# Separate load semaphore for the identity table, and a shorter softmax-denominator path for the last item's attention output

A Trainium2 kernel in raw Bass, reviewed for correctness before it was run.

## The reference

~~~python
import numpy as np
import jax
import jax.numpy as jnp
def _softmax(x, axis=-1):
    return jax.nn.softmax(x, axis=axis)
def _gelu(x):
    return jax.nn.gelu(x, approximate=True)
def _silu(x):
    return jax.nn.silu(x)
def _sigmoid(x):
    return jax.nn.sigmoid(x)
def _layernorm(x, axis=-1, eps=1e-05):
    m = jnp.mean(x, axis=axis, keepdims=True)
    v = jnp.var(x, axis=axis, keepdims=True)
    return (x - m) / jnp.sqrt(v + eps)
def _scatter_add(tgt, idx, src, axis=0):
    return tgt.at[idx].add(src)
def _segment_sum(src, seg, n):
    return jax.ops.segment_sum(src, seg, n)
kernel_name = 'mk_hybrid_d1_jaxref_r8_ac3e63'
def setup_inputs(seed: int=0):
    np.random.seed(seed)
    _w = jnp.asarray
    def _L0_attn_a_setup():
        import jax, jax.numpy as jnp
        import numpy as np
        D_MODEL = 128
        N_HEADS = 16
        HEAD_DIM = D_MODEL // N_HEADS
        SCALE = HEAD_DIM ** (-0.5)
        def apply_rotary(x):
            seq_len = x.shape[-2]
            freqs = 10000.0 ** (jnp.arange(0, HEAD_DIM, 2.0, dtype=jnp.float32) / HEAD_DIM)
            t = jnp.arange(seq_len, dtype=jnp.float32)
            angles = t[:, None] * freqs[None, :]
            sin = jnp.sin(angles)[None, None]
            cos = jnp.cos(angles)[None, None]
            x1, x2 = (x[..., ::2], x[..., 1::2])
            return jnp.concatenate([x1 * cos - x2 * sin, x2 * cos + x1 * sin], axis=-1)
        key = jax.random.key(seed)
        ks = jax.random.split(key, 5)
        B, T = (2, 256)
        std = D_MODEL ** (-0.5)
        return {'x': jax.random.normal(ks[0], (B, T, D_MODEL), dtype=jnp.float32), 'qkv_w': jax.random.normal(ks[1], (D_MODEL, 3 * D_MODEL), dtype=jnp.float32) * std, 'qkv_b': jnp.zeros((3 * D_MODEL,), dtype=jnp.float32), 'out_w': jax.random.normal(ks[2], (D_MODEL, D_MODEL), dtype=jnp.float32) * std, 'out_b': jnp.zeros((D_MODEL,), dtype=jnp.float32)}
    _L0_attn_a_in = _L0_attn_a_setup()
    def _L0_attn_b_setup():
        import jax, jax.numpy as jnp
        import numpy as np
        D_MODEL = 128
        N_HEADS = 16
        HEAD_DIM = D_MODEL // N_HEADS
        SCALE = HEAD_DIM ** (-0.5)
        def apply_rotary(x):
            seq_len = x.shape[-2]
            freqs = 10000.0 ** (jnp.arange(0, HEAD_DIM, 2.0, dtype=jnp.float32) / HEAD_DIM)
            t = jnp.arange(seq_len, dtype=jnp.float32)
            angles = t[:, None] * freqs[None, :]
            sin = jnp.sin(angles)[None, None]
            cos = jnp.cos(angles)[None, None]
            x1, x2 = (x[..., ::2], x[..., 1::2])
            return jnp.concatenate([x1 * cos - x2 * sin, x2 * cos + x1 * sin], axis=-1)
        key = jax.random.key(seed)
        ks = jax.random.split(key, 5)
        B, T = (2, 256)
        std = D_MODEL ** (-0.5)
        return {'x': jax.random.normal(ks[0], (B, T, D_MODEL), dtype=jnp.float32), 'qkv_w': jax.random.normal(ks[1], (D_MODEL, 3 * D_MODEL), dtype=jnp.float32) * std, 'qkv_b': jnp.zeros((3 * D_MODEL,), dtype=jnp.float32), 'out_w': jax.random.normal(ks[2], (D_MODEL, D_MODEL), dtype=jnp.float32) * std, 'out_b': jnp.zeros((D_MODEL,), dtype=jnp.float32)}
    _L0_attn_b_in = _L0_attn_b_setup()
    def _L0_ffn_setup():
        import jax, jax.numpy as jnp
        import numpy as np
        B, S, H, F, G = (8, 256, 128, 512, 128)
        EPS = 1e-05
        def _dequant(q, scales, g):
            K, N = q.shape
            w = (q.astype(jnp.float32) - 128.0).reshape(K // g, g, N) * scales[:, None, :]
            return w.reshape(K, N)
        key = jax.random.key(seed)
        ks = jax.random.split(key, 8)
        x = jax.random.normal(ks[0], (B, S, H), dtype=jnp.float32)
        ln_gamma = jnp.ones((H,), jnp.float32)
        ln_beta = jnp.zeros((H,), jnp.float32)
        fc1_q = jax.random.randint(ks[1], (H, F), 0, 32, dtype=jnp.int32)
        fc2_q = jax.random.randint(ks[2], (F, H), 0, 32, dtype=jnp.int32)
        fc1_scales = jax.random.uniform(ks[3], (H // G, F), jnp.float32) * 0.02 + 0.001
        fc2_scales = jax.random.uniform(ks[4], (F // G, H), jnp.float32) * 0.02 + 0.001
        fc1_bias = jax.random.normal(ks[5], (F,), jnp.float32) * 0.02
        fc2_bias = jax.random.normal(ks[6], (H,), jnp.float32) * 0.02
        return {'x': x, 'ln_gamma': ln_gamma, 'ln_beta': ln_beta, 'fc1_q': fc1_q, 'fc1_scales': fc1_scales, 'fc1_bias': fc1_bias, 'fc2_q': fc2_q, 'fc2_scales': fc2_scales, 'fc2_bias': fc2_bias}
    _L0_ffn_in = _L0_ffn_setup()
    _d = {'L0_attn_a_x': _L0_attn_a_in['x'], 'L0_attn_a_qkv_w': _L0_attn_a_in['qkv_w'], 'L0_attn_a_qkv_b': _L0_attn_a_in['qkv_b'], 'L0_attn_a_out_w': _L0_attn_a_in['out_w'], 'L0_attn_a_out_b': _L0_attn_a_in['out_b'], 'L0_attn_b_qkv_w': _L0_attn_b_in['qkv_w'], 'L0_attn_b_qkv_b': _L0_attn_b_in['qkv_b'], 'L0_attn_b_out_w': _L0_attn_b_in['out_w'], 'L0_attn_b_out_b': _L0_attn_b_in['out_b'], 'L0_ffn_ln_gamma': _L0_ffn_in['ln_gamma'], 'L0_ffn_ln_beta': _L0_ffn_in['ln_beta'], 'L0_ffn_fc1_q': _L0_ffn_in['fc1_q'], 'L0_ffn_fc1_scales': _L0_ffn_in['fc1_scales'], 'L0_ffn_fc1_bias': _L0_ffn_in['fc1_bias'], 'L0_ffn_fc2_q': _L0_ffn_in['fc2_q'], 'L0_ffn_fc2_scales': _L0_ffn_in['fc2_scales'], 'L0_ffn_fc2_bias': _L0_ffn_in['fc2_bias']}
    _x0 = _d['L0_attn_a_x']
    _d['L0_attn_a_x'] = jax.random.normal(jax.random.fold_in(jax.random.key(seed), 1), (16, 512, 128), dtype=_x0.dtype)
    del _x0
    return _d
def reference(L0_attn_a_x, L0_attn_a_qkv_w, L0_attn_a_qkv_b, L0_attn_a_out_w, L0_attn_a_out_b, L0_attn_b_qkv_w, L0_attn_b_qkv_b, L0_attn_b_out_w, L0_attn_b_out_b, L0_ffn_ln_gamma, L0_ffn_ln_beta, L0_ffn_fc1_q, L0_ffn_fc1_scales, L0_ffn_fc1_bias, L0_ffn_fc2_q, L0_ffn_fc2_scales, L0_ffn_fc2_bias):
    def _L0_attn_a_ref(x, qkv_w, qkv_b, out_w, out_b):
        import jax, jax.numpy as jnp
        import numpy as np
        D_MODEL = 128
        N_HEADS = 16
        HEAD_DIM = D_MODEL // N_HEADS
        SCALE = HEAD_DIM ** (-0.5)
        def apply_rotary(x):
            seq_len = x.shape[-2]
            freqs = 10000.0 ** (jnp.arange(0, HEAD_DIM, 2.0, dtype=jnp.float32) / HEAD_DIM)
            t = jnp.arange(seq_len, dtype=jnp.float32)
            angles = t[:, None] * freqs[None, :]
            sin = jnp.sin(angles)[None, None]
            cos = jnp.cos(angles)[None, None]
            x1, x2 = (x[..., ::2], x[..., 1::2])
            return jnp.concatenate([x1 * cos - x2 * sin, x2 * cos + x1 * sin], axis=-1)
        B, T, D = x.shape
        qkv = x @ qkv_w + qkv_b
        q, k, v = jnp.split(qkv, 3, axis=-1)
        def to_heads(a):
            return a.reshape(B, T, N_HEADS, HEAD_DIM).transpose(0, 2, 1, 3)
        q, k, v = (to_heads(q), to_heads(k), to_heads(v))
        q = apply_rotary(q)
        k = apply_rotary(k)
        scores = jnp.einsum('bhqd,bhkd->bhqk', q, k) * SCALE
        weights = jax.nn.softmax(scores, axis=-1)
        attn = jnp.einsum('bhqk,bhkd->bhqd', weights, v)
        attn = attn.transpose(0, 2, 1, 3).reshape(B, T, D)
        return attn @ out_w + out_b
    def _L0_attn_b_ref(x, qkv_w, qkv_b, out_w, out_b):
        import jax, jax.numpy as jnp
        import numpy as np
        D_MODEL = 128
        N_HEADS = 16
        HEAD_DIM = D_MODEL // N_HEADS
        SCALE = HEAD_DIM ** (-0.5)
        def apply_rotary(x):
            seq_len = x.shape[-2]
            freqs = 10000.0 ** (jnp.arange(0, HEAD_DIM, 2.0, dtype=jnp.float32) / HEAD_DIM)
            t = jnp.arange(seq_len, dtype=jnp.float32)
            angles = t[:, None] * freqs[None, :]
            sin = jnp.sin(angles)[None, None]
            cos = jnp.cos(angles)[None, None]
            x1, x2 = (x[..., ::2], x[..., 1::2])
            return jnp.concatenate([x1 * cos - x2 * sin, x2 * cos + x1 * sin], axis=-1)
        B, T, D = x.shape
        qkv = x @ qkv_w + qkv_b
        q, k, v = jnp.split(qkv, 3, axis=-1)
        def to_heads(a):
            return a.reshape(B, T, N_HEADS, HEAD_DIM).transpose(0, 2, 1, 3)
        q, k, v = (to_heads(q), to_heads(k), to_heads(v))
        q = apply_rotary(q)
        k = apply_rotary(k)
        scores = jnp.einsum('bhqd,bhkd->bhqk', q, k) * SCALE
        weights = jax.nn.softmax(scores, axis=-1)
        attn = jnp.einsum('bhqk,bhkd->bhqd', weights, v)
        attn = attn.transpose(0, 2, 1, 3).reshape(B, T, D)
        return attn @ out_w + out_b
    def _L0_ffn_ref(x, ln_gamma, ln_beta, fc1_q, fc1_scales, fc1_bias, fc2_q, fc2_scales, fc2_bias):
        import jax, jax.numpy as jnp
        import numpy as np
        B, S, H, F, G = (8, 256, 128, 512, 128)
        EPS = 1e-05
        def _dequant(q, scales, g):
            K, N = q.shape
            w = (q.astype(jnp.float32) - 128.0).reshape(K // g, g, N) * scales[:, None, :]
            return w.reshape(K, N)
        residual = x
        mu = jnp.mean(x, axis=-1, keepdims=True)
        var = jnp.mean(jnp.square(x - mu), axis=-1, keepdims=True)
        h = (x - mu) * jax.lax.rsqrt(var + EPS) * ln_gamma + ln_beta
        hf = h.reshape(-1, H)
        w1 = _dequant(fc1_q, fc1_scales, G)
        y = hf @ w1 + fc1_bias
        y = jax.nn.silu(y)
        w2 = _dequant(fc2_q, fc2_scales, G)
        z = y @ w2 + fc2_bias
        return residual + 0.5 * z.reshape(residual.shape)
    x = L0_attn_a_x
    x = x + _L0_attn_a_ref(_layernorm(x, axis=-1), L0_attn_a_qkv_w, L0_attn_a_qkv_b, L0_attn_a_out_w, L0_attn_a_out_b)
    x = x + _L0_ffn_ref(_layernorm(x, axis=-1), L0_ffn_ln_gamma, L0_ffn_ln_beta, L0_ffn_fc1_q, L0_ffn_fc1_scales, L0_ffn_fc1_bias, L0_ffn_fc2_q, L0_ffn_fc2_scales, L0_ffn_fc2_bias)
    x = x + _L0_attn_b_ref(_layernorm(x, axis=-1), L0_attn_b_qkv_w, L0_attn_b_qkv_b, L0_attn_b_out_w, L0_attn_b_out_b)
    x = x + _L0_ffn_ref(_layernorm(x, axis=-1), L0_ffn_ln_gamma, L0_ffn_ln_beta, L0_ffn_fc1_q, L0_ffn_fc1_scales, L0_ffn_fc1_bias, L0_ffn_fc2_q, L0_ffn_fc2_scales, L0_ffn_fc2_bias)
    return x
_drawn_inputs = setup_inputs
def setup_inputs(seed=0):
    import zlib
    import numpy as np
    out = dict(_drawn_inputs(seed))
    spreads = {'L0_attn_a_qkv_b': (0.0, 0.1),
     'L0_attn_a_out_b': (0.0, 0.1),
     'L0_attn_b_qkv_b': (0.0, 0.8),
     'L0_attn_b_out_b': (0.0, 0.8),
     'L0_ffn_ln_gamma': (1.0, 0.2),
     'L0_ffn_ln_beta': (0.0, 0.1)}
    factors = {'L0_attn_b_qkv_w': 8.0,
     'L0_attn_b_out_w': 8.0,
     'L0_ffn_fc1_bias': 8.0,
     'L0_ffn_fc2_bias': 8.0}
    for name, (base, spread) in spreads.items():
        noise = np.random.default_rng([zlib.crc32(name.encode()), seed]).standard_normal(out[name].shape)
        drawn = base * np.exp(spread * noise) if base else spread * noise
        out[name] = jnp.asarray(drawn.astype(out[name].dtype))
    for name, factor in factors.items():
        out[name] = (out[name] * factor).astype(out[name].dtype)
    return out
~~~

## The kernel before

This version passed the check below.

Parts that the change does not touch are left out, as marked.

~~~python
from contextlib import ExitStack
import concourse.bass as bass
from concourse import mybir
from concourse.alu_op_type import AluOpType as ALU
F32 = mybir.dt.float32
BF16 = mybir.dt.bfloat16
I32 = mybir.dt.int32
ACT = mybir.ActivationFunctionType
AX_X = mybir.AxisListType.X
P = 128
BATCH, TOK, D = 16, 512, 128
HEADS, HD = 16, 8
FF = 512
LAYERS = 2
ITEMS = LAYERS * BATCH
R = TOK // P
QUADS = 4
FC = FF // P
UNITS = HEADS * R
SLOTS = QUADS * R
QK_ROWS = 8
MAX_ROW = 7
VCOLS = 32
SCALE = HD ** -0.5
EPS = 1e-5
RING = 3
HALVES_SWAPPED = [p ^ (HD // 2) for p in range(32)]
PBUF = 4
def per_row(bias):
    return bias.rearrange("u (o n) -> u o n", o=1).to_broadcast([P, R, D])
def wait_past(eng, sem, value):
    if not isinstance(value, int) or value > 0:
        eng.wait_ge(sem, value)
def pass_alone(eng, passed):
    eng.sem_inc(passed, 1)
def ring_before(i):
    return i - RING if i >= RING else [63, 61, 62][i] - UNITS
def stages(T):
    return dict(ln=0 <= T + 3 < ITEMS, proj=0 <= T + 2 < ITEMS, mx=0 <= T + 1 < ITEMS,
                attn=0 <= T < ITEMS, out=0 <= T - 1 < ITEMS, ffn=0 <= T - 2 < ITEMS, next_attn=0 <= T + 1 < ITEMS, next_ln=0 <= T + 4 < ITEMS, first_ln=T + 3 == 0, first_proj=T + 2 == 0)
STEADY = dict(ln=True, proj=True, mx=True, attn=True, out=True, ffn=True, next_attn=True, next_ln=True, first_ln=False, first_proj=False)
HT_SLOT, XT_SLOT, FC1_SLOTS, QK_SLOTS, OUT_SLOT, FC2_SLOTS, V_SLOT = 1, 0, [5, 6, 7, 8], [3, 4], 9, [10, 11], 14
MAXT_SLOTS = [13, 2]
O_SLOTS = [5, 9, 13, 1]
PART_SLOTS = [(0, 0, 7), (1, 0, 9), (1, 1, 10)]
Q_PART2_SLOT = 8
LOOP_FROM, LOOP_TO = 4, 28
FIRST, LAST = -3, ITEMS + 1
TAIL = ITEMS - 3
def run_bodies(eng, body, before={}):
    for T in range(FIRST, LOOP_FROM):
        if T in before:
            before[T]()
        body(T, T % 2, stages(T))
    with eng.Fori(LOOP_FROM // 2, LOOP_TO // 2) as u:
        body(2 * u, 0, STEADY)
        body(2 * u + 1, 1, STEADY)
    for T in range(LOOP_TO, LAST + 1):
        body(T, T % 2, stages(T))
def hybrid_layers(nc, x, w_attn, b_qk, b_v, b_out, gamma, beta, fc1_q, fc1_s, fc1_b, fc2_q, fc2_s, fc2_b,
                  cos_t, sin_t, ident_t, out):
    with ExitStack() as ctx:
        def sb(name, shape, dt=F32):
            return ctx.enter_context(nc.sbuf_tensor(name, shape, dt))
        def ps(name, shape, dt=F32):
            return ctx.enter_context(nc.psum_tensor(name, shape, dt))
        def sem(name):
            return ctx.enter_context(nc.semaphore(name))
        hidden = nc.dram_tensor("hidden", (BATCH, P, R * D), F32, kind="Internal").ap()
        qk_dram = nc.dram_tensor("qk_dram", (2, P, QK_ROWS, TOK), BF16, kind="Internal").ap()
        o_dram = nc.dram_tensor("o_dram", (QUADS, 4, VCOLS, TOK), F32, kind="Internal").ap()
        l_dram = nc.dram_tensor("l_dram", (P, TOK // HD), F32, kind="Internal").ap()
# ... lines 73 to 132 left out
        LN_IN, LN_A, LN_B = range(3)
        stats = sb("stats", [P, 3, R, 6])
        mean_var = sb("mean_var", [P, 3, R, 2])
        var_eps = sb("var_eps", [P, 3, R])
        rstd = sb("rstd", [P, 3, R])
        s_bank = [ps(f"s_bank{i}", [P, TOK]) for i in range(RING)]
        t_bank = [ps(f"t_bank{i}", [P, TOK]) for i in range(RING)]
        o_bank = ps("o_bank", [P, TOK])
        misc = ps("misc", [P, TOK])
        misc_bf = misc[:, 0:TOK // 2].bitcast(BF16)
        def exp_bank(i, on):
            return t_bank[i % RING] if on["mx"] else (t_bank + [s_bank[0]])[i % (RING + 1)]
        def tail_fc1_bank(c):
            return s_bank[1 + c % 2]
        tables_loaded = sem("tables_loaded")
        const_loaded = sem("const_loaded")
        fill_ready = sem("fill_ready")
        fill_written = sem("fill_written")
        dve_setup = sem("dve_setup")
        pool_setup = sem("pool_setup")
        qk_w_loaded = sem("qk_w_loaded")
        v_w_loaded = sem("v_w_loaded")
        out_w_loaded = sem("out_w_loaded")
        qk_w_ok = sem("qk_w_ok")
        v_w_ok = sem("v_w_ok")
        out_w_ok = sem("out_w_ok")
        x_in_loaded = sem("x_in_loaded")
# ... lines 160 to 199 left out
        fc1_ready = sem("fc1_ready")
        fc1_copied = sem("fc1_copied")
        y_done = sem("y_done")
        silu_done = sem("silu_done")
        x2_base_done = sem("x2_base_done")
        fc2_ready = sem("fc2_ready")
        x2_done = sem("x2_done")
        stored = sem("stored")
        sp_passed = sem("sp_passed")
        dve_passed = sem("dve_passed")
        pool_passed = sem("pool_passed")
        block = ctx.enter_context(nc.Block())
        n_tables, n_const = 3, 8
        def normalise(eng, which, dst, src):
            for r in range(R):
                nm = eng.tensor_scalar(dst[:, r, :], src[:, r, :], mean_var[:, which, r, 0:1],
                                       rstd[:, which, r:r + 1], ALU.subtract, ALU.mult)
            nm.then_inc(ln_norm[which], 1)
        def o_copy(eng, copy, b, g):
            eng.wait_ge(pv_done, 16 * b + 4 * (g + 1))
            wait_past(eng, o_written[g % 2], 32 * b + 16 * (g // 2))
            copy(o_sb[:, g % 2, :], o_bank[:, :]).then_inc(o_copied, 1)
        def rotate(eng, side, b):
            n = 4 * b + 2 * side
            eng.wait_ge(lin_copied, 2 * b + side + 1)
            wait_past(eng, rope_sum, 2 * b + side)
            eng.tensor_tensor(rope_a[:, :], lin[side][:, :], cos_sb[:, :], ALU.mult).then_inc(rope_done, 1)
            eng.wait_ge(swap_done, 2 * b + side + 1)
            eng.tensor_tensor(rope_b[:, :], swapped[side][:, :], sin_sb[:, :], ALU.mult).then_inc(rope_done, 1)
            eng.wait_ge(rope_done, n + 2)
            wait_past(eng, part_rest, 4 * (b - 1) + 2 * side + 1)
# ... lines 231 to 243 left out
        def _(sp):
# ... lines 245 to 248 left out
                sp.dma_start(w_v[:, :], w_attn[layer, :, 2, :]).then_inc(v_w_loaded, 16)
                sp.dma_start(v_bias[:, :, :], per_row(b_v[layer:layer + 1])).then_inc(v_w_loaded, 16)
            def load_out_weights(layer):
                sp.dma_start(w_out[:, :], w_attn[layer, :, 3, :]).then_inc(out_w_loaded, 16)
                sp.dma_start(out_bias[:, :, :], per_row(b_out[layer:layer + 1])).then_inc(out_w_loaded, 16)
            def rows_of(b, layer):
                return x[b] if layer == 0 else hidden[b - BATCH]
            def max_rows_in(b, par, pair):
                sp.wait_ge(maxT_copied, 2 * b + pair + 1)
                for g in (2 * pair, 2 * pair + 1):
                    for s in range(2):
                        sp.dma_start(q_stack[par][64 * s + MAX_ROW:64 * s + MAX_ROW + 3 * HD:HD, 2 * g:2 * g + 2, :],
                                     max_rows[12 * (g % 2) + 6 * s:12 * (g % 2) + 6 * s + 6, pair, :]).then_inc(max_rows_loaded[g], 16)
            def o_out(b, g):
                if g == 0:
                    wait_past(sp, l_loaded, 16 * b)
                    wait_past(sp, o_loaded, 16 * b)
                sp.wait_ge(o_copied, 4 * b + g + 1)
                sp.dma_start(o_dram[g].rearrange("j c n -> (j c) n"), o_sb[:, g % 2, :]).then_inc(o_written[g % 2], 16)
            def stack_in(b, par, g):
                wait_past(sp, t_ready, UNITS * (b - 2) + 16 * (g + 1))
                for side, dst in ((0, q_stack[par]), (1, k_stack[par])):
                    src = qk_dram[side].rearrange("(p s d) t n -> p (s d t) n", s=2, d=HD)
                    sp.dma_start(dst[:, 2 * g:2 * g + 2, :],
                                 src[2 * g:2 * g + 2].rearrange("p r n -> r p n")).then_inc(stack_loaded[g], 16)
            def body(T, par, on, in_layer=0, res_layer=0, store_layer=0, reload_qk=False, reload_v=False,
                     reload_out=False):
                if on["proj"]:
                    if reload_qk:
                        sp.wait_ge(lin_copied, 2 * BATCH)
                        load_qk_weights(1)
                        sp.wait_ge(qk_w_loaded, 64)
                    sp.sem_inc(qk_w_ok, 1)
                if on["mx"]:
                    if reload_v:
                        sp.wait_ge(v_done, BATCH)
                        load_v_weights(1)
                        sp.wait_ge(v_w_loaded, 64)
                    sp.sem_inc(v_w_ok, 1)
                if on["out"]:
                    b = T - 1
                    o_out(b, 3)
                    for i in range(2):
                        sp.wait_ge(o_written[i], 32 * (b + 1))
                    pass_alone(sp, sp_passed)
                    wait_past(sp, l_inverted, b)
                    sp.dma_start(l_sb[:, :], o_dram[:, :, HD, :].rearrange("g j (a n) -> (g j) a n", a=HD)).then_inc(l_loaded, 16)
                    wait_past(sp, attn_scaled, b)
                    sp.dma_start(attn_raw[:, :], o_dram[:, :, 0:HD, :].rearrange("g j d n -> (g j) d n")).then_inc(o_loaded, 16)
                if on["attn"]:
                    wait_past(sp, x_biased_done, T)
                    if res_layer:
                        sp.wait_ge(stored, 16 * (T - BATCH + 1))
                    pass_alone(sp, sp_passed)
                    sp.dma_start(x_res[:, :, :].rearrange("p r d -> p (r d)"), rows_of(T, res_layer)).then_inc(x_res_loaded, 16)
                if on["attn"]:
                    max_rows_in(T, par, 1)
                if on["out"]:
                    b = T - 1
                    sp.wait_ge(l_inverted, b + 1)
                    wait_past(sp, l_bc_loaded, 16 * b)
                    sp.dma_start(l_dram, l_inv[:, :]).then_inc(l_written, 16)
                    sp.wait_ge(l_written, 16 * (b + 1))
                    sp.dma_start(l_bc[:, :], l_dram.rearrange("(h a) (o n) -> h o (a n)", a=HD, o=1)
                                 .to_broadcast([HEADS, HD, TOK])).then_inc(l_bc_loaded, 16)
                if on["attn"]:
                    o_out(T, 0)
                if on["proj"]:
                    b = T + 2
                    for g in range(QUADS):
# ... lines 319 to 321 left out
                    for n, t, m in ((0, 0, 3), (1, 3, 3), (2, 6, 1)):
                        sp.dma_start(qk_dram[0, :, t:t + m, :], qp[:, n:n + 1, :].to_broadcast([P, m, TOK])).then_inc(parts_written, 16)
                if on["attn"]:
                    o_out(T, 1)
# ... lines 326 to 331 left out
                if on["ffn"]:
# ... lines 333 to 335 left out
                    dst = hidden[b] if store_layer == 0 else out[b - BATCH]
                    sp.dma_start(dst, x2[:, :, :].rearrange("p r d -> p (r d)")).then_inc(stored, 16)
                if on["proj"]:
                    b = T + 2
# ... lines 340 to 348 left out
                if on["attn"]:
# ... lines 350 to 354 left out
                    sp.sem_inc(out_w_ok, 1)
                if on["next_ln"]:
                    b = T + 4
                    wait_past(sp, ln_norm[LN_IN], b)
                    if in_layer:
                        sp.wait_ge(stored, 16 * (b - BATCH + 1))
                    pass_alone(sp, sp_passed)
                    sp.dma_start(x_in[:, :, :].rearrange("p r d -> p (r d)"), rows_of(b, in_layer)).then_inc(x_in_loaded, 16)
                if on["proj"]:
                    stack_in(T + 2, par, 2)
                    stack_in(T + 2, par, 3)
            def single(T):
                body(T, T % 2, stages(T), in_layer=int(T + 4 >= BATCH), res_layer=int(T >= BATCH),
                     store_layer=int(T - 2 >= BATCH), reload_qk=T + 2 == BATCH, reload_v=T + 1 == BATCH, reload_out=T == BATCH)
            sp.dma_start(x_in[:, :, :].rearrange("p r d -> p (r d)"), rows_of(0, 0)).then_inc(x_in_loaded, 16)
            load_qk_weights(0)
            for dst, src in ((ident, ident_t), (cos_sb, cos_t), (sin_sb, sin_t)):
                sp.dma_start(dst[:, :], src).then_inc(tables_loaded, 16)
            sp.wait_ge(fill_ready, 2)
            for s in range(2):
                sp.dma_start(qk_dram[s, :, MAX_ROW, :], fill[:, s, :]).then_inc(fill_written, 16)
            load_v_weights(0)
            load_out_weights(0)
            sp.wait_ge(qk_w_loaded, 32)
            single(FIRST)
            single(FIRST + 1)
            sp.wait_ge(v_w_loaded, 32)
            sp.wait_ge(out_w_loaded, 32)
            for T in range(FIRST + 2, LOOP_FROM):
                single(T)
            with sp.Fori(LOOP_FROM // 2, 6) as u:
# ... lines 386 to 392 left out
            for T in range(LOOP_TO, LAST + 1):
                single(T)
            sp.wait_ge(stored, 16 * ITEMS)
        @block.tensor
        def _(pe):
            last_misc = [None]
            def misc_free():
                if last_misc[0] is not None:
                    wait_past(pe, *last_misc[0])
            def body(T, par, on):
                def score_max_pair(g, qt, a):
                    b = T + 1
                    if qt == 0 and a == 0:
                        pe.wait_ge(stack_loaded[g], 32 * (b + 1))
                    for s in range(2):
                        i = 16 * g + 4 * qt + 2 * a + s
                        wait_past(pe, s_max, UNITS * b + ring_before(i) + 1)
                        rows = slice(64 * s, 64 * s + 64)
                        nc.tensor.matmul(s_bank[i % RING][:, :], q_stack[1 - par][rows, 2 * g + a, qt * P:(qt + 1) * P],
                                         k_stack[1 - par][rows, 2 * g + a, :], start=True, stop=True).then_inc(s_ready, 1)
                def score_exp_pair(g, kc, a):
                    b = T
                    if kc == 0 and a == 0:
                        pe.wait_ge(max_rows_loaded[g], 32 * (b + 1))
                    for s in range(2):
                        i = 16 * g + 4 * kc + 2 * a + s
                        if on["mx"] or i < RING:
                            wait_past(pe, exp_done, UNITS * b + ring_before(i) + 1)
                        elif i == RING:
                            pe.wait_ge(s_max, UNITS * ITEMS)
                        else:
                            pe.wait_ge(exp_done, UNITS * b + i - RING)
                        rows = slice(64 * s, 64 * s + 64)
                        nc.tensor.matmul(exp_bank(i, on)[:, :], k_stack[par][rows, 2 * g + a, kc * P:(kc + 1) * P],
                                         q_stack[par][rows, 2 * g + a, :], start=True, stop=True).then_inc(t_ready, 1)
                def weighted_sum(b, vpar, k):
                    g, kc = divmod(k, R)
                    if k == 0:
                        pe.wait_ge(v_done, b + 1)
                    if kc == 0:
                        wait_past(pe, o_copied, 4 * b + g)
                    pe.wait_ge(exp_done, UNITS * b + 4 * (k + 1))
                    for j in range(4):
                        mm = nc.tensor.matmul(o_bank[32 * j:32 * j + 32, :], v_sb[vpar][:, kc, 4 * g + j, :],
                                              probs[:, k % PBUF, j, :], start=kc == 0, stop=kc == R - 1)
                    mm.then_inc(pv_done, 1)
                def transpose_rows(src, b, normed, ready, copied):
                    pe.wait_ge(normed, b + 1)
                    misc_free()
                    for r in range(R):
# ... lines 443 to 445 left out
                def project_qk(n):
                    b = T + 2
                    if n == 0:
                        pe.wait_ge(qk_w_ok, b + 1)
                        pe.wait_ge(xT_copied, b + 1)
                    misc_free()
                    nc.tensor.matmul(misc[:, :], w_qk[:, n, :], xnT[par][:, :], start=True, stop=True).then_inc(qk_ready, 1)
                    last_misc[0] = (lin_copied, 2 * b + n + 1)
                def project_v():
                    b = T + 1
                    pe.wait_ge(v_w_ok, b + 1)
                    misc_free()
                    for r in range(R):
# ... lines 459 to 461 left out
                    last_misc[0] = (v_done, b + 1)
                def max_to_rows(b, pair):
                    pe.wait_ge(max_split, 16 * b + 8 * (pair + 1))
                    misc_free()
                    for r in range(R):
# ... lines 467 to 471 left out
                def project_out():
                    b = T - 1
                    pe.wait_ge(attn_scaled, b + 1)
                    pe.wait_ge(out_w_ok, b + 1)
                    misc_free()
                    for r in range(R):
# ... lines 478 to 481 left out
                def fc1(c):
                    b = T - 2
                    if c == 0:
                        pe.wait_ge(hT_copied, b + 1)
                    if on["mx"]:
                        bank = misc
                        misc_free()
                        last_misc[0] = (fc1_copied, 4 * b + c + 1)
                    else:
                        bank = tail_fc1_bank(c)
                        pe.wait_ge(s_max, UNITS * ITEMS)
                        wait_past(pe, y_done, 4 * (b - TAIL) + c + 1 - 2)
                    nc.tensor.matmul(bank[:, :], w1[:, c * P:(c + 1) * P], hT[:, :], start=True, stop=True).then_inc(fc1_ready, 1)
                def fc2(r):
                    b = T - 2
                    if r == 0:
                        pe.wait_ge(silu_done, 4 * (b + 1))
                        misc_free()
                    for c in range(FC):
# ... lines 501 to 507 left out
                for k in range(SLOTS):
# ... lines 509 to 525 left out
                    if k == V_SLOT and on["mx"]:
                        project_v()
                    if k == MAXT_SLOTS[1] and on["attn"]:
                        max_to_rows(T, 1)
                    if k == MAXT_SLOTS[0] and on["mx"]:
                        max_to_rows(T + 1, 0)
                    if on["attn"]:
                        score_exp_pair(g, n, 1)
                    if on["mx"]:
                        score_max_pair(g, n, 1)
                    if k in FC2_SLOTS and on["ffn"]:
                        fc2(2 * FC2_SLOTS.index(k) + 1)
                    if k == 0 and on["out"]:
                        weighted_sum(T - 1, 1 - par, SLOTS - 1)
                    if k > 0 and on["attn"]:
                        weighted_sum(T, par, k - 1)
            run_bodies(pe, body, {FIRST + 1: lambda: pe.wait_ge(tables_loaded, 16 * n_tables),
                                  FIRST + 2: lambda: pe.wait_ge(dve_setup, 4)})
        @block.scalar
        def _(act):
            for dst, src in (
                (q1_int[:, :], fc1_q), (s1[:, :], fc1_s.to_broadcast([P, FF])),
                (q2_int[:, :, :], fc2_q.rearrange("(c p) n -> p c n", p=P)),
                (s2[:, :, :].rearrange("p c n -> p (c n)"), fc2_s.to_broadcast([P, FF])),
                (gamma_sb[:, :], gamma), (beta_sb[:, :], beta), (fc1_bias[:, :], fc1_b), (fc2_bias_in[:, :, :], per_row(fc2_b)),
            ):
                act.dma_start(dst, src).then_inc(const_loaded, 16)
            def body(T, par, on):
                def exps(k, a):
                    if a == 0:
                        wait_past(act, pv_done, 16 * T + k + 1 - PBUF)
                    for s in range(2):
                        i = 4 * k + 2 * a + s
                        act.wait_ge(t_ready, UNITS * T + i + 1)
                        nc.scalar.activation(probs[:, k % PBUF, 2 * a + s, :], exp_bank(i, on)[:, :], ACT.Exp,
                                             scale=SCALE).then_inc(exp_done, 1)
                def max_rows_copy(b, pair):
                    act.wait_ge(maxT_ready, 2 * b + pair + 1)
                    for g in (2 * pair, 2 * pair + 1):
                        wait_past(act, max_rows_loaded[g], 32 * b)
                    nc.scalar.copy(max_rows[:, pair, :], misc_bf[0:24, :]).then_inc(maxT_copied, 1)
                def part_copy(side, n):
                    b = T + 2
# ... lines 569 to 574 left out
                    src = rotated[side] if n == 0 else rest[side]
                    nc.scalar.copy(parts[side][:, n, :], src[:, :]).then_inc(part_copied, 1)
                def add_bias(side):
                    b = T + 2
# ... lines 579 to 593 left out
                for k in range(SLOTS):
# ... lines 595 to 612 left out
                    if k == HT_SLOT and on["ffn"]:
# ... lines 614 to 616 left out
                        nc.scalar.activation(hT[:, :], misc[:, :], ACT.Identity, bias=beta_sb[:, 0:1],
                                             scale=gamma_sb[:, 0:1]).then_inc(hT_copied, 1)
                    if k == MAXT_SLOTS[1] and on["attn"]:
                        max_rows_copy(T, 1)
                    if k == MAXT_SLOTS[0] and on["mx"]:
                        max_rows_copy(T + 1, 0)
                    if on["attn"]:
                        exps(k, 1)
            run_bodies(act, body, {FIRST + 2: lambda: act.wait_ge(dve_setup, 4)})
        @block.vector
        def _(dve):
            nc.vector.memset(fill[:, 0, :], 0.0).then_inc(fill_ready, 1)
            nc.vector.memset(fill[:, 1, :], 1.0).then_inc(fill_ready, 1)
            def prepare():
                dve.wait_ge(pool_setup, 5)
                dve.wait_ge(tables_loaded, 16 * n_tables)
                nc.vector.tensor_copy(ident_bf[:, :], ident[:, :])
                dve.wait_ge(const_loaded, 16 * n_const)
                nc.vector.scalar_tensor_tensor(out=w1[:, :], in0=q1_int[:, :], scalar=-128.0, in1=s1[:, :],
                                               op0=ALU.add, op1=ALU.mult).then_inc(dve_setup, 1)
                nc.vector.scalar_tensor_tensor(out=w2[:, :, :], in0=q2_int[:, :, :], scalar=-128.0, in1=s2[:, :, :],
                                               op0=ALU.add, op1=ALU.mult).then_inc(dve_setup, 1)
                dve.wait_ge(dve_setup, 2)
                nc.vector.tensor_scalar(w2[:, :, :], w2[:, :, :], 0.25, None, ALU.mult).then_inc(dve_setup, 1)
                nc.vector.tensor_scalar(fc1_bias_half[:, :], fc1_bias[:, :], 0.5, None, ALU.mult)
                nc.vector.tensor_scalar(fc2_bias_half[:, :, :], fc2_bias_in[:, :, :], 0.5, None, ALU.mult).then_inc(dve_setup, 1)
            def layer_norm_stats(which, src, b):
                for r in range(R):
                    st = nc.vector.bn_stats(stats[:, which, r, :], src[:, r, :])
                st.then_inc(ln_stat[which], 1)
            def layer_norm_variance(which, b):
# ... lines 648 to 653 left out
                nc.vector.tensor_scalar(var_eps[:, which, :], mean_var[:, which, :, 1], EPS, None, ALU.add)\
                    .then_inc(ln_stat[which], 1)
            def layer_norm_apply(which, dst, src, b):
                dve.wait_ge(ln_rstd[which], b + 1)
                normalise(dve, which, dst, src)
            def body(T, par, on):
                def maxima(k, a):
# ... lines 661 to 664 left out
                    for s in range(2):
                        i = 4 * k + 2 * a + s
                        dve.wait_ge(s_ready, UNITS * b + i + 1)
                        nc.vector.tensor_reduce(neg_max[:, g, qt, s, a:a + 1], s_bank[i % RING][:, :], AX_X, ALU.max,
                                                negate=True).then_inc(s_max, 1)
                def swap_halves(side):
                    b = T + 2
                    wait_past(dve, rope_done, 4 * (b - 1) + 2 * side + 2)
                    dve.wait_ge(lin_copied, 2 * b + side + 1)
                    pass_alone(dve, dve_passed)
                    nc.vector.stream_shuffle(swapped[side][:, :], lin[side][:, :], HALVES_SWAPPED).then_inc(swap_done, 1)
                def silu(c):
                    b = T - 2
# ... lines 678 to 680 left out
                    nc.vector.scalar_tensor_tensor(out=act_sb[:, c, :], in0=fc1_t[:, c % 2, :], scalar=1.0,
                                                   in1=fc1_y[:, c % 2, :], op0=ALU.add, op1=ALU.mult).then_inc(silu_done, 1)
                for k in range(SLOTS):
                    if on["mx"]:
# ... lines 685 to 689 left out
                    if k in FC1_SLOTS and on["ffn"] and not on["mx"]:
# ... lines 691 to 693 left out
                        nc.vector.tensor_scalar(fc1_y[:, c % 2, :], tail_fc1_bank(c)[:, :],
                                                fc1_bias[:, c:c + 1], None, ALU.add).then_inc(y_done, 1)
                    if k == 0 and on["ffn"] and not on["attn"]:
                        wait_past(dve, hT_ready, T - 2)
                        layer_norm_apply(LN_B, hn, h0, T - 2)
                    if k == 1 and on["ln"]:
                        dve.wait_ge(x_in_loaded, 16 * (T + 4))
                        layer_norm_stats(LN_IN, x_in, T + 3)
                    if k == 2 and on["ln"]:
                        layer_norm_variance(LN_IN, T + 3)
                        if on["first_ln"]:
                            layer_norm_apply(LN_IN, xn, x_in, 0)
                    if k - 1 in QK_SLOTS and on["proj"]:
                        swap_halves(QK_SLOTS.index(k - 1))
                        if on["first_proj"]:
                            rotate(dve, QK_SLOTS.index(k - 1), 0)
                    if k == 4 and on["out"]:
                        b = T - 1
                        dve.wait_ge(l_loaded, 16 * (b + 1))
                        wait_past(dve, l_written, 16 * b)
                        nc.vector.reciprocal(l_inv[:, :], l_sb[:, :]).then_inc(l_inverted, 1)
                    if k - 1 in FC1_SLOTS and on["ffn"]:
                        silu(FC1_SLOTS.index(k - 1))
                    if k == Q_PART2_SLOT and on["first_proj"]:
                        part_subtract(dve, 0, 0, 0)
                    if k == Q_PART2_SLOT and on["proj"]:
                        b = T + 2
                        dve.wait_ge(part_rest, 4 * b + 1)
                        wait_past(dve, parts_written, 96 * b)
                        nc.vector.tensor_copy(parts[0][:, 1, :], rest[0][:, :]).then_inc(q_part2_copied, 1)
                    if k == Q_PART2_SLOT and on["first_proj"]:
                        part_subtract(dve, 0, 1, 0)
                        part_subtract(dve, 1, 0, 0)
# ... lines 727 to 747 left out
                    if k == OUT_SLOT + 4 and on["out"]:
                        layer_norm_variance(LN_B, T - 1)
                    if k == V_SLOT and on["mx"]:
                        b = T + 1
                        dve.wait_ge(v_ready, b + 1)
                        wait_past(dve, pv_done, 16 * (b - 1))
                        nc.vector.tensor_tensor(v_sb[1 - par][:, :, :, 0:HD].rearrange("p r h d -> p (r h) d"),
                                                misc[:, :].rearrange("p (m d) -> p m d", d=HD),
                                                v_bias[:, :, :].rearrange("p r (h d) -> p (r h) d", d=HD),
                                                ALU.add).then_inc(v_done, 1)
                    if on["mx"]:
                        maxima(k, 1)
                    if k == OUT_SLOT + 2 and on["out"]:
                        dve.wait_ge(ln_norm[LN_A], T)
                        layer_norm_stats(LN_B, h0, T - 1)
            run_bodies(dve, body, {FIRST + 2: prepare})
        @block.gpsimd
        def _(pool):
            nc.gpsimd.memset(neg_half[:, :], -0.5).then_inc(pool_setup, 1)
            pool.wait_ge(pool_setup, 1)
            def fix_v_columns():
                for i in range(2):
                    nc.gpsimd.memset(v_sb[i][:, :, :, :], 0.0).then_inc(pool_setup, 1)
                pool.wait_ge(pool_setup, 3)
                for i in range(2):
                    nc.gpsimd.memset(v_sb[i][:, :, :, HD:HD + 1], 1.0).then_inc(pool_setup, 1)
                pool.wait_ge(tables_loaded, 16 * n_tables)
            def inverse_deviation(which, b):
                pool.wait_ge(ln_stat[which], 3 * (b + 1))
# ... lines 777 to 795 left out
            def body(T, par, on):
                if on["attn"]:
                    split_max(T, 3)
                if on["out"]:
# ... lines 800 to 803 left out
                    nc.gpsimd.tensor_tensor(flat(x_biased), flat(x_res), flat(out_bias), ALU.add).then_inc(x_biased_done, 1)
                if on["ln"]:
                    b = T + 3
                    inverse_deviation(LN_IN, b)
                if on["ln"] and not on["first_ln"]:
                    wait_past(pool, xT_ready, b)
                    pool.wait_ge(ln_rstd[LN_IN], b + 1)
                    pass_alone(pool, pool_passed)
                    normalise(pool, LN_IN, xn, x_in)
                if on["mx"]:
                    split_max(T + 1, 0)
                if on["proj"] and not on["first_proj"]:
                    rotate(pool, 0, T + 2)
                    rotate(pool, 1, T + 2)
                if on["out"]:
                    b = T - 1
                    pool.wait_ge(o_loaded, 16 * (b + 1))
                    pool.wait_ge(l_bc_loaded, 16 * (b + 1))
                    wait_past(pool, out_ready, b)
                    nc.gpsimd.tensor_tensor(attnT[:, :], attn_raw[:, :], l_bc[:, :], ALU.mult).then_inc(attn_scaled, 1)
                if on["proj"] and not on["first_proj"]:
                    part_subtract(pool, 0, 0, T + 2)
                if on["mx"]:
                    split_max(T + 1, 1)
                if on["proj"] and not on["first_proj"]:
                    part_subtract(pool, 0, 1, T + 2)
                    part_subtract(pool, 1, 0, T + 2)
                if on["out"]:
                    inverse_deviation(LN_A, T - 1)
                if on["proj"] and not on["first_proj"]:
                    part_subtract(pool, 1, 1, T + 2)
                if on["out"]:
                    b = T - 1
                    pool.wait_ge(ln_norm[LN_A], b + 1)
                    nc.gpsimd.tensor_tensor(flat(x1_h0), flat(x1), flat(h0), ALU.add).then_inc(x2_base_done, 1)
                    pool.wait_ge(x2_base_done, 2 * b + 1)
                    wait_past(pool, x2_done, b)
                    nc.gpsimd.tensor_tensor(flat(x2_base), flat(x1_h0), flat(fc2_bias_half), ALU.add).then_inc(x2_base_done, 1)
                if on["mx"]:
                    split_max(T + 1, 2)
                if on["out"]:
                    inverse_deviation(LN_B, T - 1)
                if on["out"] and on["next_attn"]:
                    b = T - 1
                    wait_past(pool, hT_ready, b)
                    pool.wait_ge(ln_rstd[LN_B], b + 1)
                    pass_alone(pool, pool_passed)
                    normalise(pool, LN_B, hn, h0)
            run_bodies(pool, body, {FIRST + 1: fix_v_columns,
                                    FIRST + 2: lambda: pool.wait_ge(dve_setup, 4)})
def kernel(**inputs):
    import numpy as np
    from concourse import bacc
    from concourse.bass_utils import run_bass_kernel_spmd
    a = {n: np.asarray(v) for n, v in inputs.items()}
    even, odd = np.arange(0, HD, 2), np.arange(1, HD, 2)
    cols = (np.arange(HEADS)[:, None] * HD + np.concatenate([even, odd])[None]).ravel()
    w_attn, b_qk, b_v, b_out = [], [], [], []
    for n in ("L0_attn_a", "L0_attn_b"):
# ... lines 863 to 872 left out
    cos_t = np.tile(np.concatenate([cos, cos]), (HEADS, 1)).astype(np.float32)
    sin_t = np.tile(np.concatenate([-sin, sin]), (HEADS, 1)).astype(np.float32)
# ... lines 875 to 886 left out
    args = [nc.dram_tensor(n, v.shape, mybir.dt.from_np(v.dtype), kind="ExternalInput").ap() for n, v in arrays.items()]
    args.append(nc.dram_tensor("out_0", (BATCH, P, R * D), F32, kind="ExternalOutput").ap())
# ... lines 889 to 893 left out
~~~

## The change

The identity matrix gets its own semaphore and is loaded ahead of the QK weights, so the first transposes on the tensor engine no longer wait for the rotary tables. The vector engine takes its own wait on those tables before the trip in which it rotates.
For the last item there is nothing left to overlap. The denominators are therefore broadcast straight from `o_dram` into `l_bc`, inverted in place on the vector engine and multiplied there, instead of making a round trip through `l_dram` and the Pool engine.
The flag `next_attn`, which equals `mx`, is dropped.

~~~diff
--- before.py
+++ after.py
@@ -36,10 +36,12 @@
 def ring_before(i):
     return i - RING if i >= RING else [63, 61, 62][i] - UNITS
 def stages(T):
     return dict(ln=0 <= T + 3 < ITEMS, proj=0 <= T + 2 < ITEMS, mx=0 <= T + 1 < ITEMS,
-                attn=0 <= T < ITEMS, out=0 <= T - 1 < ITEMS, ffn=0 <= T - 2 < ITEMS, next_attn=0 <= T + 1 < ITEMS, next_ln=0 <= T + 4 < ITEMS, first_ln=T + 3 == 0, first_proj=T + 2 == 0)
-STEADY = dict(ln=True, proj=True, mx=True, attn=True, out=True, ffn=True, next_attn=True, next_ln=True, first_ln=False, first_proj=False)
+                attn=0 <= T < ITEMS, out=0 <= T - 1 < ITEMS, ffn=0 <= T - 2 < ITEMS,
+                next_ln=0 <= T + 4 < ITEMS, first_ln=T + 3 == 0, first_proj=T + 2 == 0, last_out=T == ITEMS)
+STEADY = dict(ln=True, proj=True, mx=True, attn=True, out=True, ffn=True,
+              next_ln=True, first_ln=False, first_proj=False, last_out=False)
 HT_SLOT, XT_SLOT, FC1_SLOTS, QK_SLOTS, OUT_SLOT, FC2_SLOTS, V_SLOT = 1, 0, [5, 6, 7, 8], [3, 4], 9, [10, 11], 14
 MAXT_SLOTS = [13, 2]
 O_SLOTS = [5, 9, 13, 1]
 PART_SLOTS = [(0, 0, 7), (1, 0, 9), (1, 1, 10)]
@@ -143,8 +145,9 @@
         def exp_bank(i, on):
             return t_bank[i % RING] if on["mx"] else (t_bank + [s_bank[0]])[i % (RING + 1)]
         def tail_fc1_bank(c):
             return s_bank[1 + c % 2]
+        ident_loaded = sem("ident_loaded")
         tables_loaded = sem("tables_loaded")
         const_loaded = sem("const_loaded")
         fill_ready = sem("fill_ready")
         fill_written = sem("fill_written")
@@ -208,9 +211,9 @@
         sp_passed = sem("sp_passed")
         dve_passed = sem("dve_passed")
         pool_passed = sem("pool_passed")
         block = ctx.enter_context(nc.Block())
-        n_tables, n_const = 3, 8
+        n_tables, n_const = 2, 8
         def normalise(eng, which, dst, src):
             for r in range(R):
                 nm = eng.tensor_scalar(dst[:, r, :], src[:, r, :], mean_var[:, which, r, 0:1],
                                        rstd[:, which, r:r + 1], ALU.subtract, ALU.mult)
@@ -257,9 +260,10 @@
                 sp.wait_ge(maxT_copied, 2 * b + pair + 1)
                 for g in (2 * pair, 2 * pair + 1):
                     for s in range(2):
                         sp.dma_start(q_stack[par][64 * s + MAX_ROW:64 * s + MAX_ROW + 3 * HD:HD, 2 * g:2 * g + 2, :],
-                                     max_rows[12 * (g % 2) + 6 * s:12 * (g % 2) + 6 * s + 6, pair, :]).then_inc(max_rows_loaded[g], 16)
+                                     max_rows[12 * (g % 2) + 6 * s:12 * (g % 2) + 6 * s + 6, pair, :])\
+                            .then_inc(max_rows_loaded[g], 16)
             def o_out(b, g):
                 if g == 0:
                     wait_past(sp, l_loaded, 16 * b)
                     wait_past(sp, o_loaded, 16 * b)
@@ -290,10 +294,15 @@
                     o_out(b, 3)
                     for i in range(2):
                         sp.wait_ge(o_written[i], 32 * (b + 1))
                     pass_alone(sp, sp_passed)
-                    wait_past(sp, l_inverted, b)
-                    sp.dma_start(l_sb[:, :], o_dram[:, :, HD, :].rearrange("g j (a n) -> (g j) a n", a=HD)).then_inc(l_loaded, 16)
+                    if on["last_out"]:
+                        sp.wait_ge(attn_scaled, b)
+                        sp.dma_start(l_bc[:, :], o_dram[:, :, HD:HD + 1, :].rearrange("g j o n -> (g j) o n")
+                                     .to_broadcast([HEADS, HD, TOK])).then_inc(l_bc_loaded, 16)
+                    else:
+                        wait_past(sp, l_inverted, b)
+                        sp.dma_start(l_sb[:, :], o_dram[:, :, HD, :].rearrange("g j (a n) -> (g j) a n", a=HD)).then_inc(l_loaded, 16)
                     wait_past(sp, attn_scaled, b)
                     sp.dma_start(attn_raw[:, :], o_dram[:, :, 0:HD, :].rearrange("g j d n -> (g j) d n")).then_inc(o_loaded, 16)
                 if on["attn"]:
                     wait_past(sp, x_biased_done, T)
@@ -302,9 +311,9 @@
                     pass_alone(sp, sp_passed)
                     sp.dma_start(x_res[:, :, :].rearrange("p r d -> p (r d)"), rows_of(T, res_layer)).then_inc(x_res_loaded, 16)
                 if on["attn"]:
                     max_rows_in(T, par, 1)
-                if on["out"]:
+                if on["out"] and not on["last_out"]:
                     b = T - 1
                     sp.wait_ge(l_inverted, b + 1)
                     wait_past(sp, l_bc_loaded, 16 * b)
                     sp.dma_start(l_dram, l_inv[:, :]).then_inc(l_written, 16)
@@ -366,10 +375,11 @@
             def single(T):
                 body(T, T % 2, stages(T), in_layer=int(T + 4 >= BATCH), res_layer=int(T >= BATCH),
                      store_layer=int(T - 2 >= BATCH), reload_qk=T + 2 == BATCH, reload_v=T + 1 == BATCH, reload_out=T == BATCH)
             sp.dma_start(x_in[:, :, :].rearrange("p r d -> p (r d)"), rows_of(0, 0)).then_inc(x_in_loaded, 16)
+            sp.dma_start(ident[:, :], ident_t).then_inc(ident_loaded, 16)
             load_qk_weights(0)
-            for dst, src in ((ident, ident_t), (cos_sb, cos_t), (sin_sb, sin_t)):
+            for dst, src in ((cos_sb, cos_t), (sin_sb, sin_t)):
                 sp.dma_start(dst[:, :], src).then_inc(tables_loaded, 16)
             sp.wait_ge(fill_ready, 2)
             for s in range(2):
                 sp.dma_start(qk_dram[s, :, MAX_ROW, :], fill[:, s, :]).then_inc(fill_written, 16)
@@ -538,9 +548,9 @@
                     if k == 0 and on["out"]:
                         weighted_sum(T - 1, 1 - par, SLOTS - 1)
                     if k > 0 and on["attn"]:
                         weighted_sum(T, par, k - 1)
-            run_bodies(pe, body, {FIRST + 1: lambda: pe.wait_ge(tables_loaded, 16 * n_tables),
+            run_bodies(pe, body, {FIRST + 1: lambda: pe.wait_ge(ident_loaded, 16),
                                   FIRST + 2: lambda: pe.wait_ge(dve_setup, 4)})
         @block.scalar
         def _(act):
             for dst, src in (
@@ -628,9 +638,9 @@
             nc.vector.memset(fill[:, 0, :], 0.0).then_inc(fill_ready, 1)
             nc.vector.memset(fill[:, 1, :], 1.0).then_inc(fill_ready, 1)
             def prepare():
                 dve.wait_ge(pool_setup, 5)
-                dve.wait_ge(tables_loaded, 16 * n_tables)
+                dve.wait_ge(ident_loaded, 16)
                 nc.vector.tensor_copy(ident_bf[:, :], ident[:, :])
                 dve.wait_ge(const_loaded, 16 * n_const)
                 nc.vector.scalar_tensor_tensor(out=w1[:, :], in0=q1_int[:, :], scalar=-128.0, in1=s1[:, :],
                                                op0=ALU.add, op1=ALU.mult).then_inc(dve_setup, 1)
@@ -706,9 +716,16 @@
                     if k - 1 in QK_SLOTS and on["proj"]:
                         swap_halves(QK_SLOTS.index(k - 1))
                         if on["first_proj"]:
                             rotate(dve, QK_SLOTS.index(k - 1), 0)
-                    if k == 4 and on["out"]:
+                    if k == 4 and on["last_out"]:
+                        b = T - 1
+                        dve.wait_ge(l_bc_loaded, 16 * (b + 1))
+                        nc.vector.reciprocal(l_bc[:, :], l_bc[:, :]).then_inc(l_inverted, 1)
+                        dve.wait_ge(l_inverted, b + 1)
+                        dve.wait_ge(o_loaded, 16 * (b + 1))
+                        nc.vector.tensor_tensor(attnT[:, :], attn_raw[:, :], l_bc[:, :], ALU.mult).then_inc(attn_scaled, 1)
+                    if k == 4 and on["out"] and not on["last_out"]:
                         b = T - 1
                         dve.wait_ge(l_loaded, 16 * (b + 1))
                         wait_past(dve, l_written, 16 * b)
                         nc.vector.reciprocal(l_inv[:, :], l_sb[:, :]).then_inc(l_inverted, 1)
@@ -759,9 +776,9 @@
                         maxima(k, 1)
                     if k == OUT_SLOT + 2 and on["out"]:
                         dve.wait_ge(ln_norm[LN_A], T)
                         layer_norm_stats(LN_B, h0, T - 1)
-            run_bodies(dve, body, {FIRST + 2: prepare})
+            run_bodies(dve, body, {FIRST + 1: lambda: dve.wait_ge(tables_loaded, 16 * n_tables), FIRST + 2: prepare})
         @block.gpsimd
         def _(pool):
             nc.gpsimd.memset(neg_half[:, :], -0.5).then_inc(pool_setup, 1)
             pool.wait_ge(pool_setup, 1)
@@ -814,9 +831,9 @@
                     split_max(T + 1, 0)
                 if on["proj"] and not on["first_proj"]:
                     rotate(pool, 0, T + 2)
                     rotate(pool, 1, T + 2)
-                if on["out"]:
+                if on["out"] and not on["last_out"]:
                     b = T - 1
                     pool.wait_ge(o_loaded, 16 * (b + 1))
                     pool.wait_ge(l_bc_loaded, 16 * (b + 1))
                     wait_past(pool, out_ready, b)
@@ -842,9 +859,9 @@
                 if on["mx"]:
                     split_max(T + 1, 2)
                 if on["out"]:
                     inverse_deviation(LN_B, T - 1)
-                if on["out"] and on["next_attn"]:
+                if on["out"] and on["mx"]:
                     b = T - 1
                     wait_past(pool, hT_ready, b)
                     pool.wait_ge(ln_rstd[LN_B], b + 1)
                     pass_alone(pool, pool_passed)
~~~

## The check

The check is the build for the chip, then a run in the instruction-level simulator with its race detector on. The run must end, and the outputs must be finite and agree with the reference within bounds. The ways it can end:

A. it passes
B. a data race: two accesses to the same memory (SBUF, PSUM or DRAM) that nothing orders, a PSUM bank conflict among them
C. a semaphore race: a wait that different increments can meet, or an increment or clear that is not ordered with a wait and can change what the wait sees
D. deadlock or hang: instructions wait on each other for ever, whether the build finds the cycle, the simulator stops, or the run times out
E. NaN or inf turns up in an output or on the way
F. wrong values: finite, but they differ from the reference by more than the check allows
G. a read of memory that was never written or still holds another tile's data, or an access out of bounds
H. the build refuses the kernel: no space, an operand or instruction that the hardware rules do not allow, or a check of the builder such as low-precision accumulation
I. the chip stops the program with an error

## The review, before the run

**Trip selection.** `last_out=T == ITEMS` is true only at T=32, inside the unrolled tail (28 to 33). There `out` is on with b=31, `ffn` is on with item 30, and `attn`, `mx` and `proj` are off. `STEADY` carries `last_out=False`. `next_attn` and `mx` were both `0 <= T + 1 < ITEMS`, so the Pool guard is unchanged. A leftover use in hidden lines would be a KeyError, but the only visible use was replaced.

**attnT, the least trusted place.** The Pool version has `wait_past(pool, out_ready, b)`, which keeps the write behind the matmuls of the previous `project_out`. The new vector code has no such wait.
- At T=31 the vector engine runs `dve.wait_ge(ln_norm[LN_A], T)`, that is 31. That count means item 30 was normalised, which needs its x1, which needs `project_out(30)` to have finished.
- The new branch also waits on `l_bc_loaded`. That DMA follows `o_written`, then `o_copied` 128, then `pv_done` 512, which PE raises at T=32 slot 0, after `project_out(30)` in program order.
- The old Pool write of attnT is ordered by `sp.wait_ge(attn_scaled, b)` before the DMA. The write is ordered against all earlier users.

**l_bc.** The last reader was Pool at b=30, which raised `attn_scaled` to 31. SP waits for 31 before overwriting. Pool had itself waited for `l_bc_loaded` 496, so the earlier DMA has landed and the new one takes the count from 496 to 512. The vector engine waits for 16*32=512, inverts with identical in and out patterns, waits for `l_inverted` 32 (31 earlier trips plus this one), then multiplies.

**attn_raw and o_dram.** SP waits for both `o_written` semaphores at 32*32=1024 before either read. `attn_raw` is overwritten only after `attn_scaled` 31, and the vector engine waits for `o_loaded` 512. No later `o_out` rewrites `o_dram`.

**Shape and layout.** `o_dram[:, :, HD:HD + 1, :]` is (4,4,1,512). `(g j)` merges with stride 32*512 to give 16 by 1 by 512, broadcast to 16 by 8 by 512 into [128,512]. Row 8h+d receives head h's sum, matching `attn_raw`'s `(g j) d n`. The old path delivered the inverse in the same layout. Both sides are F32, since the sync queue already filled `l_bc` from F32 `l_dram`.

**Semaphores with a changed producer.** `attn_scaled` gets 31 Pool increments and one from the vector engine. The latter follows SP's wait for 31 through the DMA, so no wait can be met by the wrong increment. PE needs 32 and gets 32. `l_loaded` and `l_written` stop at 496. Their waits for 512 sat in branches now skipped, and the `o_out` wait for 16*32 would need a trip with T=32 attention.

**Deadlock.** At T=32 the vector engine blocks at k=4 on SP. SP needs `o_copied` 128, which needs PE's slot-0 weighted sum; that needs exponentials from T=31. The old wait on `l_loaded` stood behind the same chain. FC1 work for item 30 is merely delayed. `project_out` at slot 9 needs the vector engine's k=4 work, which does not need PE beyond slot 0 or 1.

**Pool at T=32.** Its dropped waits are implied by `ln_stat[LN_A]` at 96, which follows `project_out(31)`.

**Tables.** `tables_loaded` now counts cos and sin, 32 in all, and `n_tables` is 2. Pool waits in `fix_v_columns`, before its first rotation at T=-1. The vector engine's only rotations are at T=-2, and the new `FIRST + 1` wait precedes them; before, by waits on `tables_loaded`, they were covered only through PE. PE waits for `ident_loaded` 16 before its first transposes at T=-2, and `prepare` waits for it before `ident_bf`. SP issues all three loads before `sp.wait_ge(fill_ready, 2)`, so no cycle arises.

**Numerics.** The reciprocal and product are the same F32 operations on the same values. No PSUM bank use changes. Both vector inputs start at partition 0.

Chances: A 91%, B 3%, C 1%, D 1.5%, E 0.5%, F 1%, G 0.5%, H 1%, I 0.5%.

Forecast: A

## The result

The version passed the check.

## Which parts matter

Each of these was run through the same check:

- the change without its part at lines 294 to 306 (from `wait_past(sp, l_inverted, b)`) of the kernel before: deadlocked ("DeadlockException: Deadlock detected! / simulate(): machine quiescent with 13 timeline(s) still parked — deadlock: /   core 0 I-12381: parked on SemWait { wait: SyncWait { sync_type: semaphore, id: 169, ant_name: Some("y_done"), wait_mode: sem_ge_imm, wait_value: Some(5), wait_reg: None }, receive_overhead_ns: 8 }")
- the change without its part at lines 370 to 542 (from `load_qk_weights(0)`) of the kernel before: failed with a semaphore race ("SemaphoreRace: DVE (I-12424) waits for semaphore $101 tables_loaded >= 32, which can be met by SP (I-55) (incremented it to 16), SP (I-56) (incremented it to 32) and also by SP (I-56) (incremented it to 32), SP (I-57) (incremented it to 48): on hardware the wait may pass after either.")
- the change without its part at lines 632 to 710 (from `dve.wait_ge(tables_loaded, 16 * n_tables)`) of the kernel before: deadlocked ("DeadlockException: Deadlock detected! / simulate(): machine quiescent with 12 timeline(s) still parked — deadlock: /   core 0 I-12376: parked on SemWait { wait: SyncWait { sync_type: semaphore, id: 169, ant_name: Some("y_done"), wait_mode: sem_ge_imm, wait_value: Some(5), wait_reg: None }, receive_overhead_ns: 8 }")

## Why

The change rests on two groups of edits. In each group, edits on several engines have to agree.

**The last item's denominators (T=32, b=31).** On the SP queue `last_out` replaces the `l_sb` load by a broadcast into `l_bc` that raises `l_bc_loaded` from 496 to 512. It also skips the block holding `sp.wait_ge(l_inverted, b + 1)`. On the vector engine the branch at k=4 waits for `l_bc_loaded` 512 in place of `l_loaded` 512.

Leaving out SP's edits deadlocked. SP then reaches `sp.wait_ge(l_inverted, b + 1)`, value 32, before it issues the `l_bc` DMA. The vector engine sits at `dve.wait_ge(l_bc_loaded, 16 * (b + 1))`, which stands before the reciprocal that raises `l_inverted`. Each waits for what the other does next.

Leaving out the vector engine's edits deadlocked too. Its old branch waits for `l_loaded` 512, while SP's new branch never raises `l_loaded` past 31*16=496.

Both messages show a wait for `y_done` at 5, a downstream symptom. Among the printed waits, PE's tail FC1 gives that value at T=32 with c=2: 4*(30-29)+2+1-2=5. T=31 supplies four increments; the fifth comes from the vector engine at k=5, behind its blocked k=4 branch. If ids follow the order of the build, I-12381 and I-12376 lie too close below the vector engine's early I-12424 of the other run to be PE's, so the waiter named more likely stands in the omitted ScalarE lines.

**Buffers on that path.** `sp.wait_ge(attn_scaled, b)` holds the overwrite of `l_bc` and `attn_raw` until Pool's product for b=30 is done. Both `o_written` waits, 32*32=1024, stand before either read of `o_dram`. `dve.wait_ge(l_inverted, b + 1)` separates the in-place reciprocal from the product that reads it.

The new branch has no wait on `out_ready` for `attnT`, and needs none. Its `l_bc_loaded` wait leads back through `o_written` and `o_copied` 128 to `pv_done` 512. PE raises that at T=32 slot 0, after `project_out` for b=30 in program order.

Pool's block must be off as well. If Pool still ran it, `attnT` and `attn_scaled` would have two producers, and Pool could read `l_bc` while it is being inverted. Not run.

**Numbers.** Head h's sum, row `HD` of its block, is repeated over eight partitions. That matches the `(g j) d` order of `attn_raw`, so only the route differs.

**The table loads.** `ident` now raises `ident_loaded`, cos and sin raise `tables_loaded` to 32, and `n_tables` is 2. Leaving out the SP and PE edits kept three DMAs on `tables_loaded` against a wait for 32. The checker reported that different pairs of the three loads could meet it. A wait below the full count does not say which tables have landed. The two remaining loads are safe together because every printed wait asks for both.

PE used to wait for all three tables at `FIRST + 1`, which covered the vector engine's first rotation through `lin_copied`. PE now waits only for `ident`, so the `FIRST + 1` wait in the vector engine's `run_bodies` call replaces that cover. Without it no printed wait on `tables_loaded` leads to the rotation at T=-2. Not run.

**What is not settled.** The parts left out were bundles, so no run isolates the wait on `ident_loaded` in `prepare`, the Pool guard or the vector engine's `FIRST + 1` wait. Whether the shorter path saves time is not shown.

## On a chip

The pass gives no time, so whether the direct broadcast and the vector engine's multiply are faster on a chip rests on nothing shown. The same-engine dependency that the Trainium skill's page on VectorE perf modes warns about, a read straight after a write with no semaphore, is closed in the code by `dve.wait_ge(l_inverted, b + 1)`.

## The review in hindsight

The forecast was right. The step that decided it was counting each semaphore whose producer changed: "`l_loaded` and `l_written` stop at 496. Their waits for 512 sat in branches now skipped". The run without the vector engine's edits hung, as that count implies, since the old branch still waits for `l_loaded` 512.

The `attnT` step was also sound. It noticed that the `out_ready` wait had gone and found the chain through `pv_done` 512 that replaces it.

On the tables it saw that, by waits on `tables_loaded`, the rotations "were covered only through PE" and that the new `FIRST + 1` wait takes over.

One step could have been fuller. The deadlock paragraph follows only the combination as written. It does not say that SP's skipped `sp.wait_ge(l_inverted, b + 1)` and the vector engine's new `l_bc_loaded` wait form a cycle if only the vector engine's side changes. Both lines are printed, and the run without SP's edits deadlocked.

## What to carry to other kernels

When a special case reroutes a handoff for one trip, list every semaphore on the old route and the new, and compare final counts with the waits still executed on each engine, and check the order in which each engine waits and raises; here a one-sided edit hung either way, once on a count and once on a cycle. When a load moves to its own semaphore, change the increments and every wait count together: three DMAs against a wait for two was reported as a semaphore race. In a hang report, follow the parked wait back to the engine that should raise it, since the wait named may be only downstream.
